# Two-layer block: routed experts and attention, then state-space and gated MLP

A Trainium2 kernel in raw Bass, and a series of changes to it. Each change is traced through the code, then its result is given.

The kernel runs in phases, each a `nc.Block()` in which every engine has its own instruction stream and all ordering between engines comes from semaphores. `layer0_attention` walks `N` = 32 head pairs with two buffer sets selected by `par`: while pair n is scored, the operands of the next pair are built in the other set. A score adds `K1` times `Q1` and `K2` times `Q2`, where `K1[DH:P]` repeats the rounded K and `Q2[0:DH]` repeats the rounded Q, so that the low parts meet their high partners; `Q2[DH:K2R]` carries the row maxima. `LIST` fixes the step at which TensorE issues each small product into the two `ps_x` banks, and `DVE_AT` fixes the step at which VectorE drains those marked "v". `x_ready`, `hi_done`, `xv_done` and `xa_done` count those products and reads, and `rounded` and `reads` turn a name into the count to wait for.

## The inputs

The reference program's inputs, by name, type and shape:

~~~text
L0_attn_X: float32 [4, 1024, 128]
L0_attn_W_qkv: float32 [128, 3072]
L0_attn_W_out: float32 [1024, 128]
L0_ffn_router_w: float32 [8, 128]
L0_ffn_w_fc: float32 [8, 512, 128]
L0_ffn_w_proj: float32 [8, 128, 512]
L0_ffn_shared_fc: float32 [512, 128]
L0_ffn_shared_proj: float32 [128, 512]
L1_attn_dt: float32 [64]
L1_attn_A: float32 [64]
L1_attn_Bmat: float32 [128, 64]
L1_attn_C: float32 [64, 128]
L1_attn_D: float32 [128]
L1_attn_norm_w: float32 [128]
L1_ffn_w_gate: float32 [352, 128]
L1_ffn_w_up: float32 [352, 128]
L1_ffn_w_down: float32 [128, 352]
~~~

## The kernel

This version passes the check below. Parts that the changes do not touch are left out, as marked.

~~~python
import concourse.bass as bass
from concourse import mybir
from contextlib import ExitStack
F32 = mybir.dt.float32
F32R = mybir.dt.float32r
U32 = mybir.dt.uint32
ALU = mybir.AluOpType
ACT = mybir.ActivationFunctionType
AX = mybir.AxisListType
B, T, D = 4, 1024, 128
NT = B * T
P = 128
TILES = NT // P
TPB = T // P
CH = 512
NCH = NT // CH
H, DH = 16, 64
PAIRS = H // 2
E, FF = 8, 512
NE = E + 1
FT = FF // P
S = 64
INNER = 352
IB = [(0, 128), (128, 128), (256, 96)]
BLK = 16
LN_EPS = 1e-5
RMS_EPS = 1e-6
def layer0_norm_and_router(nc, ctx, g):
# ... lines 29 to 72 left out
    with nc.Block() as block:
        @block.sync
        def _(sp):
            for b in range(B):
                sp.dma_start(x_tok[:, b * TPB:(b + 1) * TPB, :],
                             g.inp["X"][b].rearrange("(n p) d -> p n d", p=P)).then_inc(x_in[b], 16)
                if b == 0:
                    sp.dma_start(g.ident[:, :], g.inp["ident_d"]).then_inc(consts_in, 16)
                    sp.dma_start(rw_raw[:, :], g.inp["router_wT"]).then_inc(consts_in, 16)
                    sp.dma_start(iota8[:, :], g.inp["iota8_d"]).then_inc(consts_in, 16)
        @block.gpsimd
        def _(pool):
            nc.gpsimd.memset(mhalf[:, :], -0.5).then_inc(mh_done, 1)
            pool.wait_ge(mh_done, 1)
            for b in range(B):
                pool.wait_ge(dve, 5 * b + 5)
                nc.gpsimd.tensor_tensor(rstd[:, b, :], var[:, b, :], mhalf[:, :], ALU.pow).then_inc(rstd_done, 1)
        @block.scalar
        def _(act):
            for b in range(B):
                act.wait_ge(dve, 5 * b + 3)
                nc.scalar.activation(sq[:, b % 2], x_tok[:, b * TPB:(b + 1) * TPB, :],
                                     ACT.Square).then_inc(sq_done, 1)
                if b:
                    act.wait_ge(xt_ready, b)
                    nc.scalar.activation(g.xh[:, (b - 1) * T:b * T], ps_t[(b - 1) % 2][:, :],
                                         ACT.Copy).then_inc(hi_done, 1)
            act.wait_ge(xt_ready, B)
            nc.scalar.activation(g.xh[:, (B - 1) * T:B * T], ps_t[(B - 1) % 2][:, :], ACT.Copy).then_inc(hi_done, 1)
            act.wait_ge(gap_done, 1)
            nc.scalar.activation(ratio[:, :], gap[:, :], ACT.Exp).then_inc(ratio_done, 1)
            for q in range(TILES // 8):
                act.wait_ge(ct_ready, q + 1)
                nc.scalar.activation(g.combT[:, q * 2 * CH:(q + 1) * 2 * CH], ps_c[0:2 * NE, :],
                                     ACT.Copy).then_inc(ct_done, 1)
        @block.vector
        def _(v):
# ... lines 110 to 114 left out
            def lo(b):
                v.wait_ge(hi_done, b + 1)
                nc.vector.tensor_tensor(g.xl[:, b * T:(b + 1) * T], ps_t[b % 2][:, :],
                                        g.xh[:, b * T:(b + 1) * T].bitcast(F32), ALU.subtract).then_inc(lo_done, 1)
            for b in range(B):
# ... lines 120 to 122 left out
                v.wait_ge(dve, 5 * b + 1)
                nc.vector.tensor_scalar(neg_mean[:, b, :], sums[:, b, :], -1.0 / D, None, ALU.mult).then_inc(dve, 1)
                v.wait_ge(dve, 5 * b + 2)
                nc.vector.tensor_tensor(x, x, neg_mean[:, b, :].unsqueeze(2).to_broadcast([P, TPB, D]),
# ... lines 127 to 132 left out
                nc.vector.tensor_scalar(var[:, b, :], sums[:, b, :], 1.0 / D, LN_EPS,
                                        ALU.mult, ALU.add).then_inc(dve, 1)
                v.wait_ge(rstd_done, b + 1)
                nc.vector.tensor_tensor(x, x, rstd[:, b, :].unsqueeze(2).to_broadcast([P, TPB, D]),
                                        ALU.mult).then_inc(xn_done, 1)
            lo(B - 1)
            n = 0
            def step(ins):
                nonlocal n
                n += 1
# ... lines 143 to 169 left out
        def _(pe):
            pe.wait_ge(consts_in, 48)
            for b in range(B):
                pe.wait_ge(xn_done, b + 1)
                if b >= 2:
                    pe.wait_ge(lo_done, b - 1)
                for t in range(TPB):
                    ins = nc.tensor.transpose(ps_t[b % 2][:, t * P:(t + 1) * P], x_tok[:, b * TPB + t, :], g.ident[:, :])
                ins.then_inc(xt_ready, 1)
            pe.wait_ge(rw_done, 2)
            for t in range(TILES):
                if t % TPB == 0:
                    pe.wait_ge(lo_done, t // TPB + 1)
                tok = slice(t * P, (t + 1) * P)
                out = ps_lg[:, t * E:(t + 1) * E]
                nc.tensor.matmul(out, g.xh[:, tok], rw_hi[:, :], start=True, stop=False)
                nc.tensor.matmul(out, g.xh[:, tok], rw_lo[:, :], start=False, stop=False)
                ins = nc.tensor.matmul(out, g.xl[:, tok], rw_hi[:, :], start=False, stop=True)
            ins.then_inc(lg_ready, 1)
            pe.wait_ge(comb_done, g.comb_steps)
            for q in range(TILES // 8):
                if q:
                    pe.wait_ge(ct_done, q)
                for t in range(8):
                    ins = nc.tensor.transpose(ps_c[0:2 * NE, t * P:(t + 1) * P],
                                              comb_hl[:, q * 8 + t, :].bitcast(F32), g.ident[:, :])
                ins.then_inc(ct_ready, 1)
def layer0_experts(nc, ctx, g):
    sb, pb, sem = g.scope(ctx)
    KT = NE * FT
    LAG = 3
    NR, NH, NZ = 3, 4, 4
    NW = 2
# ... lines 203 to 236 left out
    with nc.Block() as block:
        @block.sync
        def _(sp):
            sp.dma_start(sel_raw[:, :], g.inp["sel_d"]).then_inc(sel_in, 16)
            for e in range(NE):
                if e >= NW:
                    sp.wait_ge(w_lo_done, 2 * (e - NW) + 2)
                sp.dma_start(up_raw[:, e % NW, :], g.inp["upT"][e]).then_inc(w_in[e], 16)
                sp.dma_start(dn_raw[:, e % NW, :], g.inp["dnT"][e]).then_inc(w_in[e], 16)
        @block.tensor
        def _(pe):
            pe.wait_ge(sel_done, 1)
            with pe.Fori(0, NCH) as c:
                chunk = bass.ds(c * CH, CH)
                def route(e):
                    nc.tensor.matmul(ps_cb[:, :], sel[:, e * P:(e + 1) * P], g.combT[:, chunk],
                                     start=True, stop=True).then_inc(cb_ready, 1)
                def up(k):
                    e, j = divmod(k, FT)
                    pe.wait_ge(w_lo_done, 2 * e + 1)
                    if k >= NZ:
                        pe.wait_ge(relu_done, c * KT + k - NZ + 1)
                    w = slice(j * P, (j + 1) * P)
                    z = ps_z[k % NZ][:, :]
                    nc.tensor.matmul(z, up_hi[:, e, w], g.xh[:, chunk], start=True, stop=False)
                    nc.tensor.matmul(z, up_hi[:, e, w], g.xl[:, chunk], start=False, stop=False)
                    nc.tensor.matmul(z, up_lo[:, e, w], g.xh[:, chunk], start=False, stop=True).then_inc(z_ready, 1)
                def down(k):
                    e, j = divmod(k, FT)
                    if j == 0:
                        pe.wait_ge(w_lo_done, 2 * e + 2)
                        if e >= 2:
                            pe.wait_ge(mix_done, c * NE + e - 1)
                    pe.wait_ge(lo_done, c * KT + k + 1)
                    w = slice(j * P, (j + 1) * P)
                    o = ps_o[e % 2][:, :]
                    nc.tensor.matmul(o, dn_hi[:, e, w], h_hi[:, k % NH, :], start=j == 0, stop=False)
                    nc.tensor.matmul(o, dn_lo[:, e, w], h_hi[:, k % NH, :], start=False, stop=False)
                    nc.tensor.matmul(o, dn_hi[:, e, w], h_lo[:, k % NH, :], start=False,
                                     stop=j == FT - 1).then_inc(down_done, 1)
                for k in range(KT + LAG):
                    if k < KT:
                        if k and k % FT == 0:
                            pe.wait_ge(cbs_done, c * NE + k // FT)
                        up(k)
                        if k % FT == 0:
                            route(k // FT)
                    if k >= LAG:
                        down(k - LAG)
        @block.scalar
        def _(act):
            act.wait_ge(sel_in, 16)
            nc.scalar.activation(sel[:, :], sel_raw[:, :], ACT.Copy).then_inc(sel_done, 1)
            for e in range(NE):
                act.wait_ge(w_in[e], 32)
                nc.scalar.activation(up_hi[:, e, :], up_raw[:, e % NW, :], ACT.Copy).then_inc(w_hi_done, 1)
                nc.scalar.activation(dn_hi[:, e, :], dn_raw[:, e % NW, :], ACT.Copy).then_inc(w_hi_done, 1)
            with act.Fori(0, NCH) as c:
                def high(k):
                    act.wait_ge(sq_done, c * KT + k + 1)
                    if k >= NH:
                        act.wait_ge(down_done, c * KT + k - NH + 1)
                    nc.scalar.activation(h_hi[:, k % NH, :], r2[:, k % NR, :], ACT.Copy).then_inc(hi_done, 1)
                for k in range(KT + 1):
                    if k < KT:
                        act.wait_ge(z_ready, c * KT + k + 1)
                        if k >= NR:
                            act.wait_ge(sq_done, c * KT + k - NR + 1)
                        nc.scalar.activation(r[:, k % NR, :], ps_z[k % NZ][:, :], ACT.Relu).then_inc(relu_done, 1)
                        if k % FT == 2:
                            e = k // FT
                            act.wait_ge(cb_ready, c * NE + e + 1)
                            if e >= 2:
                                act.wait_ge(mix_done, c * NE + e - 1)
                            nc.scalar.activation(cbs[:, e % 2, :], ps_cb[:, :], ACT.Copy).then_inc(cbs_done, 1)
                    if k >= 1:
                        high(k - 1)
                act.wait_ge(acc_done, (c + 1) * NE)
                nc.scalar.activation(g.gT[:, bass.ds(c * CH, CH)], acc[:, :], ACT.Silu).then_inc(g_done, 1)
        @block.gpsimd
        def _(pool):
            with pool.Fori(0, NCH) as c:
                for k in range(KT):
                    pool.wait_ge(relu_done, c * KT + k + 1)
                    if k >= NR:
                        pool.wait_ge(lo_done, c * KT + k - NR + 1)
                    nc.gpsimd.tensor_tensor(r2[:, k % NR, :], r[:, k % NR, :], r[:, k % NR, :],
                                            ALU.mult).then_inc(sq_done, 1)
        @block.vector
        def _(v):
            for e in range(NE):
                v.wait_ge(w_hi_done, 2 * e + 1)
                nc.vector.tensor_tensor(up_lo[:, e, :], up_raw[:, e % NW, :], up_hi[:, e, :].bitcast(F32),
                                        ALU.subtract).then_inc(w_lo_done, 1)
                v.wait_ge(w_hi_done, 2 * e + 2)
                nc.vector.tensor_tensor(dn_lo[:, e, :], dn_raw[:, e % NW, :], dn_hi[:, e, :].bitcast(F32),
                                        ALU.subtract).then_inc(w_lo_done, 1)
            nc.vector.memset(tmp[:, 0:1], 0.0).then_inc(g_done, 1)
            with v.Fori(0, NCH) as c:
                def mix(e):
                    v.wait_ge(down_done, c * KT + (e + 1) * FT)
                    v.wait_ge(cbs_done, c * NE + e + 1)
                    if e == 0:
                        v.wait_ge(g_done, c + 1)
                        nc.vector.tensor_tensor(acc[:, :], ps_o[0][:, :], cbs[:, 0, :], ALU.mult).then_inc(mix_done, 1)
                        v.wait_ge(mix_done, c * NE + 1)
                        v.sem_inc(acc_done, 1)
                    else:
                        if e >= 2:
                            v.wait_ge(acc_done, c * NE + e)
                        nc.vector.tensor_tensor(tmp[:, :], ps_o[e % 2][:, :], cbs[:, e % 2, :],
                                                ALU.mult).then_inc(mix_done, 1)
                        v.wait_ge(mix_done, c * NE + e + 1)
                        nc.vector.tensor_tensor(acc[:, :], acc[:, :], tmp[:, :], ALU.add).then_inc(acc_done, 1)
                for k in range(KT + 1):
                    if k < KT:
                        v.wait_ge(hi_done, c * KT + k + 1)
                        nc.vector.tensor_tensor(h_lo[:, k % NH, :], r2[:, k % NR, :], h_hi[:, k % NH, :].bitcast(F32),
                                                ALU.subtract).then_inc(lo_done, 1)
                    e = (k - FT - LAG) // FT
                    if k >= FT + LAG and (k - FT - LAG) % FT == 1:
                        mix(e)
                mix(NE - 1)
def layer0_attention(nc, ctx, g):
    sb, pb, sem = g.scope(ctx)
    N = B * PAIRS
    KT = T // P
    STEPS = 2 * KT
    CK = 2 * STEPS
    SCALE = DH ** -0.5
    NM = 8
    K2R = DH + NM
    NPR = 8
    HALVES = 16
    PER_STEP = HALVES // KT
    EARLY = 2
    COPIED = 4 * 16
    PARTS = 4
    ADDS = 2 * (KT - 1)
    ADD0 = 8
    qkv = sb("qkv_raw", [P, PAIRS, 3, 2 * DH], F32)
    wout = sb("wout_raw", [P, PAIRS, D], F32)
    w_hi = sb("w_hi", [P, 3, 2 * DH], F32R)
    w_lo = sb("w_lo", [P, 3, 2 * DH], F32R)
    wo = [sb(f"wo{i}", [P, D], F32) for i in range(2)]
    Q1 = [[sb(f"Q1_{p}{x}", [P, T], F32R) for x in range(2)] for p in range(2)]
    Q2 = [[sb(f"Q2_{p}{x}", [K2R, T], F32R) for x in range(2)] for p in range(2)]
    K1 = [[sb(f"K1_{p}{x}", [P, T], F32R) for x in range(2)] for p in range(2)]
    K2 = [[sb(f"K2_{p}{x}", [K2R, T], F32R) for x in range(2)] for p in range(2)]
    vT = sb("vT", [P, T], F32)
    V = [sb(f"V{p}", [P, KT, 2 * DH], F32) for p in range(2)]
    probs = sb("probs", [P, NPR, CH], F32)
    psum_k = [[sb(f"psum_k{h}{x}", [P, CH], F32) for x in range(2)] for h in range(2)]
    rden = sb("rden", [P, CH], F32)
    attn = sb("attn", [P, CH], F32)
    mxh = sb("mxh", [P, NM, 2], F32)
    mx = sb("mx", [P, NM], F32)
    mask = sb("mask", [K2R, 2, CH], F32)
    ones = sb("ones", [P, DH], F32)
    warm = sb("warm", [P, 1], F32)
    ps_s = [pb(f"ps_s{i}", [P, CH]) for i in range(2)]
    ps_m = [pb(f"ps_m{i}", [P, CH]) for i in range(2)]
    ps_v = [pb(f"ps_v{i}", [P, CH]) for i in range(2)]
    ps_x = [pb(f"ps_x{i}", [P, CH]) for i in range(2)]
    w_in = sem("attn_w_in")
    preset = sem("preset")
    w_staged = sem("w_staged")
    wlo_staged = sem("wlo_staged")
    s_ready = sem("s_ready")
    p_done = sem("p_done")
    pv_done = sem("pv_done")
    add_done = sem("add_done")
    m_ready = sem("m_ready")
    m_done = sem("m_done")
    mx_done = sem("mx_done")
    q2_done = sem("q2_done")
    x_ready = sem("x_ready")
    hi_done = sem("qk_hi_done")
    k_copied = sem("k_copied")
    q_copied = sem("q_copied")
    xa_done = sem("xa_done")
    xv_done = sem("xv_done")
    attn_done = sem("attn_done")
    LIST = [("K0", 0, "v"), ("K1", 1, "v"), ("den1", 2, "v"), ("Q0", 3, "v"), ("max1", 6, "v"), ("out1", 7, "v"),
            ("Q1", 8, "v"), ("V0", 9, "a"), ("den0", 10, "v"), ("V1", 11, "a"), ("VT0", 13, "a"), ("max0", 14, "v"),
            ("out0", 14, "v"), ("VT1", 15, "a")]
    FIRST = ["K0", "K1", "Q0", "Q1", "V0", "V1", "VT0", "max0", "VT1"]
    DVE_AT = {1: ["K0"], 2: ["K1"], 3: ["rec1 0", "rec1 1"], 4: ["Q0"], 5: ["rec1 2", "rec1 3"], 6: ["attn1"],
              7: ["max1"], 8: ["out1"], 9: ["Q1"], 11: ["rec0 0", "rec0 1"], 12: ["rec0 2", "rec0 3"], 13: ["attn0"],
              15: ["max0", "out0"]}
    LAST = ["den1", "out1"]
    PLACE = {name: i for i, (name, _, _) in enumerate(LIST)}
    STEP = {t: [name for name, step, _ in LIST if step == t] for t in range(STEPS)}
    READER = {name: r for name, _, r in LIST}
    PER = {c: sum(r == c for r in READER.values()) for c in "av"}
    AHEAD = {c: sum(READER[n] == c for n in FIRST) for c in "av"}
    READ = {"a": xa_done, "v": xv_done}
    def nth(n, name):
        if n is N:
            return N * len(LIST) + len(FIRST) + LAST.index(name) + 1
        return FIRST.index(name) + 1 if n is None else n * len(LIST) + len(FIRST) + PLACE[name] + 1
    def reads(n, name):
        c = READER[name]
        if n is None:
            return sum(READER[k] == c for k in FIRST[:FIRST.index(name) + 1])
        if n is N:
            return N * PER[c] + AHEAD[c] + LAST.index(name) + 1
        return n * PER[c] + AHEAD[c] + sum(r == c for _, _, r in LIST[:PLACE[name] + 1])
    def rounded(n, name):
        names = FIRST if n is None else [k for k, _, _ in LIST]
        upto = sum(k[0] in "KQ" for k in names[:names.index(name) + 1])
        return upto if n is None else n * 4 + 4 + upto
# ... lines 449 to 451 left out
    def added(t):
        hf, kt = divmod(t, KT)
        return hf * ADDS + 2 * max(kt, 1)
    def half_rows(t):
        unit, at = divmod(t + KT + EARLY, KT)
        return unit, range(at * PER_STEP, (at + 1) * PER_STEP)
    def pairs(eng):
        with eng.Fori(0, N // 2) as i:
            for par in range(2):
                yield i * 2 + par, par
    with nc.Block() as block:
        @block.sync
        def _(sp):
            sp.dma_start(qkv[:, :, :, :], g.inp["qkv_d"]).then_inc(w_in, 16)
            sp.dma_start(wout[:, :, :], g.inp["wout_d"]).then_inc(w_in, 16)
            sp.dma_start(mask[DH:K2R, :, :], g.inp["mask_d"]).then_inc(w_in, 16)
            def copies(n, par):
                for name in ("K0", "K1", "Q0", "Q1"):
                    sp.wait_ge(hi_done, rounded(n, name))
                    cols = slice(int(name[1]) * CH, (int(name[1]) + 1) * CH)
                    for x in range(2):
                        if name[0] == "K":
                            sp.dma_start(K1[par][x][DH:P, cols].bitcast(F32), K1[par][x][0:DH, cols].bitcast(F32)).then_inc(k_copied, 16)
                        else:
                            sp.dma_start(Q2[par][x][0:DH, cols].bitcast(F32), Q1[par][x][0:DH, cols].bitcast(F32)).then_inc(q_copied, 16)
            copies(None, 0)
            for n, par in pairs(sp):
                copies(n, 1 - par)
            sp.wait_ge(k_copied, COPIED * (N + 1))
            sp.wait_ge(q_copied, COPIED * (N + 1))
        @block.tensor
        def _(pe):
            def other(n, par, name, b):
                o = bank(n, name)
                if n is None:
                    i = FIRST.index(name)
                    if i >= 2:
                        pe.wait_ge(READ[READER[FIRST[i - 2]]], reads(n, FIRST[i - 2]))
                elif n is N:
                    pe.wait_ge(xa_done, N * PER["a"] + AHEAD["a"])
                    pe.wait_ge(xv_done, N * PER["v"] + AHEAD["v"])
                elif PLACE[name] >= 2:
                    before = LIST[PLACE[name] - 2][0]
                    pe.wait_ge(READ[READER[before]], reads(n, before))
                elif name == "K0":
                    pe.wait_ge(xv_done, n * PER["v"] + AHEAD["v"])
                else:
                    pe.wait_ge(xa_done, n * PER["a"] + AHEAD["a"])
                if name[0] in "KQ" or name in ("V0", "V1"):
                    c = "QKV".index(name[0])
                    tok = bass.ds(b * T + int(name[1]) * CH, CH)
                    if name == "K0":
                        pe.wait_ge(w_staged, 1 if n is None else n + 2)
                        pe.wait_ge(wlo_staged, 1 if n is None else n + 2)
                    nc.tensor.matmul(o[:, :], w_hi[:, c, :], g.xh[:, tok], start=True, stop=False)
                    nc.tensor.matmul(o[:, :], w_hi[:, c, :], g.xl[:, tok], start=False, stop=False)
                    ins = nc.tensor.matmul(o[:, :], w_lo[:, c, :], g.xh[:, tok], start=False, stop=True)
                elif name in ("VT0", "VT1"):
                    pe.wait_ge(xa_done, reads(n, "V" + name[2]))
                    for t in range(CH // P):
                        col = int(name[2]) * CH + t * P
                        ins = nc.tensor.transpose(o[:, t * P:(t + 1) * P], vT[:, col:col + P], g.ident[:, :])
                elif name in ("max0", "max1"):
                    unit = 0 if n is None else n * 2 + (1 if name == "max1" else 2)
                    pe.wait_ge(mx_done, unit + 1)
                    ins = nc.tensor.matmul(o[DH:K2R, 0:P], mx[:, :], g.ident[:, :], start=True, stop=True)
                elif name in ("den0", "den1"):
                    hf = int(name[3])
                    pe.wait_ge(add_done, ADD0 + n * 2 * ADDS + (0 if hf else ADDS))
                    for x in range(2):
                        rows = slice(x * DH, (x + 1) * DH)
                        ins = nc.tensor.matmul(o[rows, :], ones[:, :], psum_k[hf][x][:, :], start=True, stop=True)
                else:
                    hf = int(name[3])
                    pe.wait_ge(attn_done, n * 2 + (1 if hf else 2))
                    ins = nc.tensor.matmul(o[:, :], wo[1 - par if hf else par][:, :], attn[:, :], start=True, stop=True)
                ins.then_inc(x_ready, 1)
            def half_row(unit, i, par, hf):
                x, t, kh = i // 8, i // 2 % 4, i % 2
                if not (isinstance(unit, int) and unit * HALVES + i < 2):
                    pe.wait_ge(m_done, unit * HALVES + i - 1)
                q = hf * CH + t * P
                nc.tensor.matmul(ps_m[i % 2][:, :], Q1[par][x][:, q:q + P], K1[par][x][:, kh * CH:(kh + 1) * CH],
                                 start=True, stop=True).then_inc(m_ready, 1)
            def values(n, par, t):
                hf, kt = divmod(t, KT)
                for x in range(2):
                    k = 2 * t + x
                    pe.wait_ge(p_done, n * CK + k + 1)
                    rows = slice(x * DH, (x + 1) * DH)
                    nc.tensor.matmul(ps_v[hf][rows, :], V[par][:, kt, rows], probs[:, k % NPR, :],
                                     start=kt == 0, stop=kt == KT - 1).then_inc(pv_done, 1)
            pe.wait_ge(preset, 3)
            for name in FIRST:
                if name == "max0":
                    pe.wait_ge(xv_done, reads(None, "Q1"))
                    pe.wait_ge(k_copied, COPIED)
                    for i in range(HALVES):
                        half_row(0, i, 0, 0)
                other(None, 0, name, 0)
            for i in range(EARLY * PER_STEP):
                half_row(1, i, 0, 1)
            for x in range(2):
                nc.tensor.matmul(ps_v[1][x * DH:(x + 1) * DH, :], ones[:, :], probs[:, x, :], start=True, stop=True)
            for n, par in pairs(pe):
                b = (n + 1) // PAIRS % B
                for t in range(STEPS):
                    hf, kt = divmod(t, KT)
                    keys, qs = slice(kt * P, (kt + 1) * P), slice(hf * CH, (hf + 1) * CH)
                    if t == 0:
                        pe.wait_ge(q_copied, COPIED * (n + 1))
                    if kt == 0:
                        pe.wait_ge(q2_done, n * 4 + 2 * hf + 2)
                    if t == KT - EARLY:
                        pe.wait_ge(xv_done, reads(n, "Q0"))
                        pe.wait_ge(k_copied, COPIED * (n + 2))
                    if t == STEPS - EARLY:
                        pe.wait_ge(xv_done, reads(n, "Q1"))
                    unit, halves = half_rows(t)
                    for x in range(2):
                        if t:
                            pe.wait_ge(p_done, n * CK + 2 * t + x - 1)
                        nc.tensor.matmul(ps_s[x][:, :], K1[par][x][:, keys], Q1[par][x][:, qs], start=True, stop=False)
                        nc.tensor.matmul(ps_s[x][:, :], K2[par][x][:, keys], Q2[par][x][:, qs],
                                         start=False, stop=True).then_inc(s_ready, 1)
                        half_row(n * 2 + unit, halves[x], par if unit == 1 else 1 - par, unit % 2)
                    for name in STEP[t]:
                        other(n, par, name, b)
                    if t >= 3 and t % 2:
                        values(n, par, t - 3)
                        values(n, par, t - 2)
                values(n, par, STEPS - 2)
                values(n, par, STEPS - 1)
            for name in LAST:
                other(N, 0, name, 0)
        @block.scalar
        def _(act):
            def stage(n, par):
                nc.scalar.activation(wo[1 - par][:, :], wout[:, bass.ds((n + 1) % PAIRS, 1), :].rearrange("p a d -> p (a d)"), ACT.Copy)
                nc.scalar.activation(w_hi[:, :, :].rearrange("p c d -> p (c d)"),
                                     qkv[:, bass.ds((n + 2) % PAIRS, 1), :, :].rearrange("p a c d -> p (a c d)"),
                                     ACT.Copy).then_inc(w_staged, 1)
            def read(n, name, par):
                if READER[name] == "v" and name[0] not in "KQ":
                    return
                o = bank(n, name)
                act.wait_ge(x_ready, nth(n, name))
                if name[0] in "KQ":
                    cols = slice(int(name[1]) * CH, (int(name[1]) + 1) * CH)
                    for x in range(2):
                        rows = o[x * DH:(x + 1) * DH, :]
                        ins = nc.scalar.activation((K1 if name[0] == "K" else Q1)[par][x][0:DH, cols], rows, ACT.Copy)
                    ins.then_inc(hi_done, 1)
                elif name in ("V0", "V1"):
                    cols = slice(int(name[1]) * CH, (int(name[1]) + 1) * CH)
                    nc.scalar.activation(vT[:, cols], o[:, :], ACT.Copy).then_inc(xa_done, 1)
                elif name in ("VT0", "VT1"):
                    half = int(name[2])
                    tiles = V[par][:, 4 * half:4 * half + 4, :].rearrange("p t d -> p (t d)")
                    nc.scalar.activation(tiles, o[:, :], ACT.Copy).then_inc(xa_done, 1)
            act.wait_ge(preset, 3)
            nc.scalar.activation(warm[:, :], ones[:, 0:1], ACT.Exp)
            act.wait_ge(w_in, 48)
            nc.scalar.activation(wo[0][:, :], wout[:, 0, :], ACT.Copy)
            nc.scalar.activation(wo[1][:, :], wout[:, 1, :], ACT.Copy)
            nc.scalar.activation(w_hi[:, :, :], qkv[:, 0, :, :], ACT.Copy).then_inc(w_staged, 1)
            for name in FIRST:
                read(None, name, 0)
                if name == "V1":
                    nc.scalar.activation(w_hi[:, :, :], qkv[:, 1, :, :], ACT.Copy).then_inc(w_staged, 1)
            for n, par in pairs(act):
                for t in range(STEPS):
                    for x in range(2):
                        k = 2 * t + x
                        act.wait_ge(s_ready, n * CK + k + 1)
                        if x == 0:
                            if t >= 4:
                                act.wait_ge(add_done, ADD0 + n * 2 * ADDS + added(t - 4))
                                act.wait_ge(pv_done, n * CK + 2 * (t - 4) + 2)
                            else:
                                act.wait_ge(add_done, ADD0 + n * 2 * ADDS + added(t + STEPS - 4) - 2 * ADDS)
                        nc.scalar.activation(probs[:, k % NPR, :], ps_s[x][:, :], ACT.Exp, scale=SCALE).then_inc(p_done, 1)
                    for name in STEP[t]:
                        read(n, name, 1 - par)
                    if t == 12:
                        stage(n, par)
        @block.gpsimd
        def _(pool):
            def rest(src):
                nc.gpsimd.tensor_tensor(w_lo[:, :, :].rearrange("p c d -> p (c d)"), src,
                                        w_hi[:, :, :].rearrange("p c d -> p (c d)").bitcast(F32),
                                        ALU.subtract).then_inc(wlo_staged, 1)
            nc.gpsimd.memset(probs[:, :, :], 0.0).then_inc(preset, 1)
            nc.gpsimd.memset(ones[:, :], 1.0).then_inc(preset, 1)
            for x in range(2):
                nc.gpsimd.memset(psum_k[1][x][:, :], 1.0).then_inc(add_done, 1)
            pool.sem_inc(add_done, ADD0 - 6)
            pool.wait_ge(w_staged, 1)
            rest(qkv[:, 0, :, :].rearrange("p c d -> p (c d)"))
            pool.wait_ge(w_staged, 2)
            rest(qkv[:, 1, :, :].rearrange("p c d -> p (c d)"))
            for n, par in pairs(pool):
                for t in range(STEPS):
                    hf, kt = divmod(t, KT)
                    if kt == 1:
                        pool.wait_ge(x_ready, nth(n, "den1") if hf else nth(n, "den0") - len(LIST))
                    if kt:
                        for x in range(2):
                            k = 2 * t + x
                            pool.wait_ge(p_done, n * CK + k + 1)
                            if kt > 1:
                                pool.wait_ge(add_done, ADD0 + n * 2 * ADDS + hf * ADDS + 2 * (kt - 2) + x + 1)
                            acc = psum_k[hf][x][:, :]
                            nc.gpsimd.tensor_tensor(acc, probs[:, (k - 2) % NPR, :] if kt == 1 else acc,
                                                    probs[:, k % NPR, :], ALU.add).then_inc(add_done, 1)
                    if t == 12:
                        pool.wait_ge(w_staged, n + 3)
                        rest(qkv[:, bass.ds((n + 2) % PAIRS, 1), :, :].rearrange("p a c d -> p (a c d)"))
        @block.vector
        def _(v):
            def half_max(unit, i):
# ... lines 673 to 676 left out
                if i == HALVES - 1:
                    v.wait_ge(m_done, unit * HALVES + HALVES)
                    nc.vector.tensor_reduce(mx[:, :], mxh[:, :, :], AX.X, ALU.max).then_inc(mx_done, 1)
            def inverse(n, hf, part):
                name = f"den{hf}"
                cols = slice(part * P, (part + 1) * P)
                v.wait_ge(x_ready, nth(n, name))
                ins = nc.vector.reciprocal(rden[:, cols], bank(n, name)[:, cols])
                if part == PARTS - 1:
                    ins.then_inc(xv_done, 1)
            def normalise(n, hf):
                v.wait_ge(xv_done, reads(n, f"den{hf}"))
                if hf == 0:
                    v.wait_ge(pv_done, n * CK + CK // 2)
                nc.vector.tensor_tensor(attn[:, :], ps_v[hf][:, :], rden[:, :], ALU.mult).then_inc(attn_done, 1)
            def read(n, name, par):
                if READER[name] != "v":
                    return
                o = bank(n, name)
                if name[0] in "KQ":
                    v.wait_ge(hi_done, rounded(n, name))
                    cols = slice(int(name[1]) * CH, (int(name[1]) + 1) * CH)
                    for x in range(2):
                        hi = K1 if name[0] == "K" else Q1
                        low = K2[par][x][0:DH, cols] if name[0] == "K" else Q1[par][x][DH:P, cols]
                        ins = nc.vector.tensor_tensor(low, o[x * DH:(x + 1) * DH, :], hi[par][x][0:DH, cols].bitcast(F32), ALU.subtract)
                    ins.then_inc(xv_done, 1)
                elif name[:3] == "max":
                    hf = int(name[3])
                    v.wait_ge(x_ready, nth(n, name))
                    for x in range(2):
                        ins = nc.vector.tensor_tensor(
                            Q2[1 - par if hf else par][x][DH:K2R, hf * CH:(hf + 1) * CH].rearrange("p (j q) -> p j q", j=4),
                            o[DH:K2R, 0:P].unsqueeze(1).to_broadcast([NM, 4, P]),
                            mask[DH:K2R, x, :].rearrange("p (j q) -> p j q", j=4), ALU.mult)
                        ins.then_inc(q2_done, 1)
                    v.wait_ge(q2_done, 2 if n is None else n * 4 + (4 if hf else 6))
                    v.sem_inc(xv_done, 1)
                else:
                    unit = n * 2 + (B * PAIRS * 2 - 1 if name == "out1" else 0)
                    v.wait_ge(x_ready, nth(n, name))
                    pair = unit // 2 % N
                    tok = bass.ds(pair // PAIRS * T + int(name[3]) * CH, CH)
                    nc.vector.tensor_tensor(g.sT[:, tok], o[:, :], g.sT[:, tok], ALU.add).then_inc(xv_done, 1)
            nc.vector.memset(g.sT[:, :], 0.0).then_inc(preset, 1)
            v.wait_ge(w_in, 48)
            for p in range(2):
                for x in range(2):
                    nc.vector.memset(K2[p][x][DH:K2R, :].bitcast(F32), 1.0).then_inc(add_done, 1)
            for name in FIRST:
                if name == "max0":
# ... lines 728 to 748 left out
QS = 8
MAGIC = 1.5 * 2.0 ** 22
# ... lines 751 to 775 left out
def layer1(nc, ctx, g):
    sb, pb, sem = g.scope(ctx)
    TC = CH // P
    NBX = TC * D // BLK
    NBI = INNER // BLK
    HT = TC // 2
    HALF = T // CH
    PER = 3 * QS
    LAST = NCH - 1
# ... lines 785 to 880 left out
    stored = sem("stored")
    def rows(b):
        return slice(b * TPB, (b + 1) * TPB)
    def blocks(ap):
        return ap.rearrange("p (n k) -> p n k", k=BLK)
# ... lines 886 to 894 left out
    def first(c):
        return isinstance(c, int) and c == 0
    def last(c):
        return isinstance(c, int) and c == LAST
    def no_result(c):
        return isinstance(c, int) and c < 2
    def no_input(c):
        return isinstance(c, int) and c >= LAST - 1
    def steps_before(c):
        return 4 * QS + c * PER - (QS if last(c) else 0)
    X_END, A_END, B_END = 2 * QS - 1, 2 * QS, 3 * QS
    with nc.Block() as block:
        @block.sync
        def _(sp):
            sp.wait_ge(w_zero, 1)
            for k, w in enumerate((g.inp["w_gate_d"], g.inp["w_up_d"])):
                for j, (lo, n) in enumerate(IB):
                    sp.dma_start(w_gu[0:n, 3 * k + j, :], w[lo:lo + n, :]).then_inc(w_in, 16)
            sp.dma_start(w_dn[:, :], g.inp["w_down_d"]).then_inc(w_in, 16)
            for b in range(B):
                sp.dma_start(x1[:, rows(b), :], g.inp["X"][b].rearrange("(n p) d -> p n d", p=P)).then_inc(x_in[b], 16)
                if b == 0:
                    for dst, src in ((bmat, g.inp["Bmat_d"]), (cmat, g.inp["C_d"]), (dcol, g.inp["D_d"]), (nw, g.inp["norm_w_d"]), (dt, g.inp["dt_d"]), (acol, g.inp["A_d"])):
                        sp.dma_start(dst[:, :], src).then_inc(c_in, 16)
            with sp.Fori(0, NCH) as c:
                sp.wait_ge(o_done, c + 1)
                dst = g.out[bass.ds(c // HALF, 1), bass.ds(c % HALF * CH, CH), :].rearrange("a (n p) d -> p (a n) d", p=P)
                sp.dma_start(dst, out_t[:, :, :]).then_inc(stored, 16)
            sp.wait_ge(stored, 16 * NCH + 1)
        @block.gpsimd
        def _(pool):
# ... lines 926 to 928 left out
            for b in range(B):
                tok = slice(b * T, (b + 1) * T)
                nc.gpsimd.tensor_tensor(g.sT[:, tok], g.sT[:, tok], g.gT[:, tok], ALU.mult).then_inc(pr_done, 1)
            def scaled(out, q):
                s, _, val, _ = q
# ... lines 934 to 940 left out
            for b in range(B):
# ... lines 942 to 947 left out
                pool.wait_ge(rstd_step, 5 * b + 1)
                nc.gpsimd.tensor_tensor(m, v, r, ALU.mult).then_inc(rstd_step, 1)
                pool.wait_ge(rstd_step, 5 * b + 2)
                nc.gpsimd.tensor_tensor(m, m, r, ALU.mult).then_inc(rstd_step, 1)
                pool.wait_ge(rstd_step, 5 * b + 3)
                nc.gpsimd.tensor_tensor(m, m, eps[:, :], ALU.add).then_inc(rstd_step, 1)
                pool.wait_ge(rstd_step, 5 * b + 4)
                nc.gpsimd.tensor_tensor(rrms[:, b % 2, :], m, mhalf[:, :], ALU.pow).then_inc(rstd_step, 1)
            def gated(c):
# ... lines 957 to 959 left out
                if not first(c):
                    pool.wait_ge(o_ready, c)
                nc.gpsimd.tensor_tensor(pr2[:, :], g.sT[:, bass.ds(c * CH, CH)], g1[:, :], ALU.mult).then_inc(pr2_done, 1)
            def hidden(c, half):
                for t in range(half * HT, (half + 1) * HT):
                    pool.wait_ge(sg_done, c * TC + t + 1)
                    nc.gpsimd.tensor_tensor(h[:, bass.ds(c % 2, 1), t, :].rearrange("p a i -> p (a i)"),
                                            sg[:, t % 2, :], up[:, t % 2, :], ALU.mult).then_inc(h_done, 1)
            def quantised_input(c, end):
                pool.wait_ge(q_step, end)
# ... lines 970 to 991 left out
        def _(act):
            act.wait_ge(c_in, 6 * 16)
            nc.scalar.activation(et[:, :], dt[:, :], ACT.Exp, scale=-1.0).then_inc(et_done, 1)
            act.wait_ge(dts_done, 1)
            nc.scalar.activation(decay[:, :], decay[:, :], ACT.Exp).then_inc(a_done, 1)
            act.wait_ge(wT_ready, 1)
            for k in range(2):
# ... lines 999 to 1094 left out
            def input_rows(c):
                return xn[:, bass.ds(c * TC, TC), :].rearrange("p t (n k) -> p (t n) k", k=BLK)
# ... lines 1097 to 1236 left out
class Shared:
    def __init__(self, nc):
        self.nc = nc
    def scope(self, ctx):
        nc = self.nc
        def sb(name, shape, dt):
            return ctx.enter_context(nc.sbuf_tensor(name, shape, dt))
        def pb(name, shape):
            return ctx.enter_context(nc.psum_tensor(name, shape, F32))
        def sem(name):
            return ctx.enter_context(nc.semaphore(name))
# ... lines 1248 to 1272 left out
def layouts(np, a):
# ... lines 1274 to 1284 left out
    return {
# ... lines 1286 to 1295 left out
        "dt_d": c(np.tile(a["L1_attn_dt"], 2).reshape(P, 1)),
        "A_d": c(np.tile(a["L1_attn_A"], 2).reshape(P, 1)),
# ... lines 1298 to 1305 left out
def kernel(**inputs):
# ... lines 1307 to 1311 left out
    for name, value in layouts(np, {k: np.asarray(v) for k, v in inputs.items()}).items():
        arrays[f"in_{name}"] = value
        args[name] = nc.dram_tensor(f"in_{name}", value.shape, mybir.dt.from_np(value.dtype), kind="ExternalInput").ap()
    out = nc.dram_tensor("out_x", (B, T, D), F32, kind="ExternalOutput").ap()
# ... lines 1316 to 1319 left out
~~~

## The check

Each version is built for the chip and then run in the instruction-level simulator with its race detector on. The run must end, and the outputs must be finite and agree with the reference within bounds. A version can fail by a data race (a PSUM bank conflict among them), a semaphore race, a deadlock, NaN or inf, wrong values, a read of memory that it has not written, or a refusal by the build. The simulator fills memory that was never written with NaN and refuses most reads of bytes that still belong to an earlier tile.

## Change 1, to the kernel above

~~~diff
--- before.py
+++ after.py
@@ -370,7 +370,6 @@
     HALVES = 16
     PER_STEP = HALVES // KT
     EARLY = 2
-    COPIED = 4 * 16
     PARTS = 4
     ADDS = 2 * (KT - 1)
     ADD0 = 8
@@ -412,21 +411,19 @@
     q2_done = sem("q2_done")
     x_ready = sem("x_ready")
     hi_done = sem("qk_hi_done")
-    k_copied = sem("k_copied")
-    q_copied = sem("q_copied")
     xa_done = sem("xa_done")
     xv_done = sem("xv_done")
     attn_done = sem("attn_done")
-    LIST = [("K0", 0, "v"), ("K1", 1, "v"), ("den1", 2, "v"), ("Q0", 3, "v"), ("max1", 6, "v"), ("out1", 7, "v"),
-            ("Q1", 8, "v"), ("V0", 9, "a"), ("den0", 10, "v"), ("V1", 11, "a"), ("VT0", 13, "a"), ("max0", 14, "v"),
-            ("out0", 14, "v"), ("VT1", 15, "a")]
+    LIST = [("K0", 0, "v"), ("K1", 1, "v"), ("den1", 2, "v"), ("Q0", 4, "v"), ("out1", 5, "v"), ("max1", 6, "v"),
+            ("Q1", 7, "v"), ("V0", 8, "a"), ("den0", 9, "v"), ("V1", 10, "a"), ("VT0", 12, "a"), ("out0", 13, "v"),
+            ("max0", 14, "v"), ("VT1", 15, "a")]
     FIRST = ["K0", "K1", "Q0", "Q1", "V0", "V1", "VT0", "max0", "VT1"]
-    DVE_AT = {1: ["K0"], 2: ["K1"], 3: ["rec1 0", "rec1 1"], 4: ["Q0"], 5: ["rec1 2", "rec1 3"], 6: ["attn1"],
-              7: ["max1"], 8: ["out1"], 9: ["Q1"], 11: ["rec0 0", "rec0 1"], 12: ["rec0 2", "rec0 3"], 13: ["attn0"],
-              15: ["max0", "out0"]}
+    DVE_AT = {1: ["K0"], 2: ["K1"], 3: ["rec1 0", "rec1 1"], 4: ["rec1 2", "rec1 3", "attn1"], 5: ["Q0"], 6: ["out1"],
+              7: ["max1"], 8: ["Q1"], 10: ["rec0 0", "rec0 1"], 11: ["rec0 2", "rec0 3"], 12: ["attn0"], 14: ["out0"],
+              15: ["max0"]}
     LAST = ["den1", "out1"]
     PLACE = {name: i for i, (name, _, _) in enumerate(LIST)}
-    STEP = {t: [name for name, step, _ in LIST if step == t] for t in range(STEPS)}
+    STEP = {step: name for name, step, _ in LIST}
     READER = {name: r for name, _, r in LIST}
     PER = {c: sum(r == c for r in READER.values()) for c in "av"}
     AHEAD = {c: sum(READER[n] == c for n in FIRST) for c in "av"}
@@ -465,20 +462,6 @@
             sp.dma_start(qkv[:, :, :, :], g.inp["qkv_d"]).then_inc(w_in, 16)
             sp.dma_start(wout[:, :, :], g.inp["wout_d"]).then_inc(w_in, 16)
             sp.dma_start(mask[DH:K2R, :, :], g.inp["mask_d"]).then_inc(w_in, 16)
-            def copies(n, par):
-                for name in ("K0", "K1", "Q0", "Q1"):
-                    sp.wait_ge(hi_done, rounded(n, name))
-                    cols = slice(int(name[1]) * CH, (int(name[1]) + 1) * CH)
-                    for x in range(2):
-                        if name[0] == "K":
-                            sp.dma_start(K1[par][x][DH:P, cols].bitcast(F32), K1[par][x][0:DH, cols].bitcast(F32)).then_inc(k_copied, 16)
-                        else:
-                            sp.dma_start(Q2[par][x][0:DH, cols].bitcast(F32), Q1[par][x][0:DH, cols].bitcast(F32)).then_inc(q_copied, 16)
-            copies(None, 0)
-            for n, par in pairs(sp):
-                copies(n, 1 - par)
-            sp.wait_ge(k_copied, COPIED * (N + 1))
-            sp.wait_ge(q_copied, COPIED * (N + 1))
         @block.tensor
         def _(pe):
             def other(n, par, name, b):
@@ -545,7 +528,6 @@
             for name in FIRST:
                 if name == "max0":
                     pe.wait_ge(xv_done, reads(None, "Q1"))
-                    pe.wait_ge(k_copied, COPIED)
                     for i in range(HALVES):
                         half_row(0, i, 0, 0)
                 other(None, 0, name, 0)
@@ -558,13 +540,10 @@
                 for t in range(STEPS):
                     hf, kt = divmod(t, KT)
                     keys, qs = slice(kt * P, (kt + 1) * P), slice(hf * CH, (hf + 1) * CH)
-                    if t == 0:
-                        pe.wait_ge(q_copied, COPIED * (n + 1))
                     if kt == 0:
                         pe.wait_ge(q2_done, n * 4 + 2 * hf + 2)
                     if t == KT - EARLY:
                         pe.wait_ge(xv_done, reads(n, "Q0"))
-                        pe.wait_ge(k_copied, COPIED * (n + 2))
                     if t == STEPS - EARLY:
                         pe.wait_ge(xv_done, reads(n, "Q1"))
                     unit, halves = half_rows(t)
@@ -575,8 +554,8 @@
                         nc.tensor.matmul(ps_s[x][:, :], K2[par][x][:, keys], Q2[par][x][:, qs],
                                          start=False, stop=True).then_inc(s_ready, 1)
                         half_row(n * 2 + unit, halves[x], par if unit == 1 else 1 - par, unit % 2)
-                    for name in STEP[t]:
-                        other(n, par, name, b)
+                    if t in STEP:
+                        other(n, par, STEP[t], b)
                     if t >= 3 and t % 2:
                         values(n, par, t - 3)
                         values(n, par, t - 2)
@@ -600,7 +579,12 @@
                     cols = slice(int(name[1]) * CH, (int(name[1]) + 1) * CH)
                     for x in range(2):
                         rows = o[x * DH:(x + 1) * DH, :]
-                        ins = nc.scalar.activation((K1 if name[0] == "K" else Q1)[par][x][0:DH, cols], rows, ACT.Copy)
+                        if name[0] == "K":
+                            nc.scalar.activation(K1[par][x][0:DH, cols], rows, ACT.Copy)
+                            ins = nc.scalar.activation(K1[par][x][DH:P, cols], rows, ACT.Copy)
+                        else:
+                            nc.scalar.activation(Q1[par][x][0:DH, cols], rows, ACT.Copy)
+                            ins = nc.scalar.activation(Q2[par][x][0:DH, cols], rows, ACT.Copy)
                     ins.then_inc(hi_done, 1)
                 elif name in ("V0", "V1"):
                     cols = slice(int(name[1]) * CH, (int(name[1]) + 1) * CH)
@@ -609,8 +593,6 @@
                     half = int(name[2])
                     tiles = V[par][:, 4 * half:4 * half + 4, :].rearrange("p t d -> p (t d)")
                     nc.scalar.activation(tiles, o[:, :], ACT.Copy).then_inc(xa_done, 1)
-            act.wait_ge(preset, 3)
-            nc.scalar.activation(warm[:, :], ones[:, 0:1], ACT.Exp)
             act.wait_ge(w_in, 48)
             nc.scalar.activation(wo[0][:, :], wout[:, 0, :], ACT.Copy)
             nc.scalar.activation(wo[1][:, :], wout[:, 1, :], ACT.Copy)
@@ -631,7 +613,8 @@
                             else:
                                 act.wait_ge(add_done, ADD0 + n * 2 * ADDS + added(t + STEPS - 4) - 2 * ADDS)
                         nc.scalar.activation(probs[:, k % NPR, :], ps_s[x][:, :], ACT.Exp, scale=SCALE).then_inc(p_done, 1)
-                    for name in STEP[t]:
+                    if t in STEP:
+                        name = STEP[t]
                         read(n, name, 1 - par)
                     if t == 12:
                         stage(n, par)
~~~

The change replaces the DMA copies into `K1[DH:P]` and `Q2[0:DH]` with ScalarE copies from PSUM, drops `k_copied`, `q_copied` and the `warm` activation, and reorders `LIST` and `DVE_AT`. Two things are to be checked: whether the remaining waits order every TensorE read of those rows after the new writes, and whether `DVE_AT` drains the banks in the order `LIST` and `reads` count.

ScalarE's `read` now issues four activations per K or Q block, and `ins.then_inc(hi_done, 1)` sits on the fourth. Its queue is strict FIFO (the Trainium skill, PSUM page). VectorE subtracts after `v.wait_ge(hi_done, rounded(n, name))` and then raises `xv_done`. TensorE waits for `reads(None, "Q1")`, which is 4, before the first `half_row`, for `reads(n, "Q0")` at step 6 and for `reads(n, "Q1")` at step 14. Each read of `K1[DH:P]` and `Q2[0:DH]` therefore follows its write. Overwrites follow `x_ready`, which TensorE raises behind the old buffer's matmuls. ScalarE's dropped `preset` wait is covered by TensorE's own, ahead of every `x_ready` and `s_ready`.

`LIST` names its "v" entries K0, K1, den1, Q0, out1, max1, Q1, den0, out0, max0. `DVE_AT` raises `xv_done` at steps 1, 2, 4, 5, 6, 7, 8, 11, 14, 15 for those ten in that order, so each `reads` count is its own name's increment. A bank is drained before its next user: den1 at 4 for out1 at 5, den0 at 11 for VT0 at 12. The fourteen steps differ, so `STEP` loses no name.

Verdict: it passes the check.

Result: the version passed the check.

## Change 2, on top of change 1

~~~diff
--- before.py
+++ after.py
@@ -392,7 +392,6 @@
     mx = sb("mx", [P, NM], F32)
     mask = sb("mask", [K2R, 2, CH], F32)
     ones = sb("ones", [P, DH], F32)
-    warm = sb("warm", [P, 1], F32)
     ps_s = [pb(f"ps_s{i}", [P, CH]) for i in range(2)]
     ps_m = [pb(f"ps_m{i}", [P, CH]) for i in range(2)]
     ps_v = [pb(f"ps_v{i}", [P, CH]) for i in range(2)]
@@ -579,12 +578,7 @@
                     cols = slice(int(name[1]) * CH, (int(name[1]) + 1) * CH)
                     for x in range(2):
                         rows = o[x * DH:(x + 1) * DH, :]
-                        if name[0] == "K":
-                            nc.scalar.activation(K1[par][x][0:DH, cols], rows, ACT.Copy)
-                            ins = nc.scalar.activation(K1[par][x][DH:P, cols], rows, ACT.Copy)
-                        else:
-                            nc.scalar.activation(Q1[par][x][0:DH, cols], rows, ACT.Copy)
-                            ins = nc.scalar.activation(Q2[par][x][0:DH, cols], rows, ACT.Copy)
+                        ins = nc.scalar.activation((K1 if name[0] == "K" else Q1)[par][x][0:DH, cols], rows, ACT.Copy)
                     ins.then_inc(hi_done, 1)
                 elif name in ("V0", "V1"):
                     cols = slice(int(name[1]) * CH, (int(name[1]) + 1) * CH)
~~~

The change deletes the `warm` buffer and makes ScalarE's `read` write each K or Q block once, into rows `0:DH` of `K1` or `Q1`. Two things are to be checked: whether rows `DH:P` of `K1` and `0:DH` of `Q2` are written before TensorE reads them, and whether `hi_done` still counts one increment per block as `rounded` expects.

In the version it starts from, the sync block holds only three loads, of `qkv`, `wout` and `mask`, and ScalarE's `read` is what fills the duplicate rows. For a K or Q block that function now writes `K1[par][x][0:DH, cols]` or `Q1[par][x][0:DH, cols]` and nothing else. VectorE writes `Q1[par][x][DH:P, cols]`, `K2[par][x][0:DH, cols]` and rows `DH:K2R` of `K2` and `Q2`. No instruction is left that writes `K1` rows 64 to 127 or `Q2` rows 0 to 63.

`ins` is now the second of two activations and still raises `hi_done` once per block, so the four prologue blocks bring it to 4, as `rounded(None, "Q1")` expects. The counts hold, so nothing stalls: VectorE raises `xv_done` to 4 and TensorE passes `pe.wait_ge(xv_done, reads(None, "Q1"))`.

The next matmul is `half_row(0, 0, 0, 0)`. Its operand `K1[par][x][:, kh * CH:(kh + 1) * CH]` is all 128 partitions of `K1[0][0]`, columns 0 to 511, and half of them were never written. The rows of `Q2` have the same fault, but scores first read them at step 0 of the loop, after this matmul.

Verdict: it reads memory that it has not written, or goes out of bounds.

Result: the version read memory that it had not written, or went out of bounds.

~~~text
RuntimeError: Attempt to read data for sbuf tensor K1_00 (id: 64) accessed memory that's potentially conflicting with
  - up_lo (line 1220, 
~~~

## Change 3, to the kernel above

~~~diff
--- before.py
+++ after.py
@@ -600,7 +600,12 @@
                     cols = slice(int(name[1]) * CH, (int(name[1]) + 1) * CH)
                     for x in range(2):
                         rows = o[x * DH:(x + 1) * DH, :]
-                        ins = nc.scalar.activation((K1 if name[0] == "K" else Q1)[par][x][0:DH, cols], rows, ACT.Copy)
+                        if name[0] == "K":
+                            nc.scalar.activation(K1[par][x][0:DH, cols], rows, ACT.Copy)
+                            ins = nc.scalar.activation(K1[par][x][DH:P, cols], rows, ACT.Copy)
+                        else:
+                            nc.scalar.activation(Q1[par][x][0:DH, cols], rows, ACT.Copy)
+                            ins = nc.scalar.activation(Q2[par][x][0:DH, cols], rows, ACT.Copy)
                     ins.then_inc(hi_done, 1)
                 elif name in ("V0", "V1"):
                     cols = slice(int(name[1]) * CH, (int(name[1]) + 1) * CH)
~~~

The change makes ScalarE's `read` also write `K1[DH:P]` and `Q2[0:DH]` from PSUM, while the DMAs of `copies` into the same rows stay. Two things are to be checked: whether `hi_done` and `rounded` order each DMA after the ScalarE write of the same bytes, and whether each ScalarE write comes after the earlier DMA and TensorE reads of that buffer.

ScalarE's four activations per block write rows `0:DH` and the duplicate rows for x = 0, then for x = 1, and `ins.then_inc(hi_done, 1)` stays on the last. The count is still one per block, and the queue is strict FIFO (the Trainium skill, PSUM page). In `copies`, `sp.wait_ge(hi_done, rounded(n, name))` precedes both DMAs of that block. Each DMA thus starts after ScalarE has written the same bytes, and stores the same values there again.

ScalarE next writes a `K1` or `Q2` set two pairs later, after `act.wait_ge(x_ready, nth(n, name))`. From n = 2 on, the K copies into the set that pair n overwrites were issued in pair n - 2, where TensorE waited at step 6 for `k_copied` of 64 * n, the sum of all K copies so far. For n = 1 they were the prologue's, awaited before its first `half_row`. Its Q copies were awaited at step 0 of pair n - 1, with `q_copied` of 64 * n.

The scores that read the set belong to pair n - 1. TensorE issues them before pair n's K0 product, and matmuls complete in program order (the Trainium skill, TensorE page). `x_ready` therefore follows both the DMAs and the reads.

Verdict: it passes the check.

Result: the version passed the check.

## Change 4, to the kernel above

~~~diff
--- before.py
+++ after.py
@@ -545,7 +545,6 @@
             for name in FIRST:
                 if name == "max0":
                     pe.wait_ge(xv_done, reads(None, "Q1"))
-                    pe.wait_ge(k_copied, COPIED)
                     for i in range(HALVES):
                         half_row(0, i, 0, 0)
                 other(None, 0, name, 0)
~~~

The change removes TensorE's wait for `k_copied` to reach `COPIED` before the first sixteen `half_row` calls of the prologue. Two things are to be checked: whether another wait orders the `half_row` reads of `K1[0][x]` rows `DH:P` after the DMAs that fill them, and whether the remaining `k_copied` waits in the loop still cover the copies that their own reads need.

`copies(None, 0)` on the sync engine waits for `hi_done` of 1 and then starts the DMA from `K1[0][0][0:DH, 0:512]` into rows `DH:P`, with `k_copied` as its completion count. The prologue's `half_row(0, 0, 0, 0)` reads `K1[0][0]` over all 128 partitions in columns 0 to 511, so it reads those bytes. Directly before it TensorE now has only `pe.wait_ge(xv_done, reads(None, "Q1"))`, a count of 4, and none of its earlier waits in this block names `k_copied`. VectorE raises that count after `v.wait_ge(hi_done, rounded(n, name))`, and it never waits for `k_copied`. The DMA and the VectorE subtraction both start from `hi_done`, and neither is ordered against the other. A DMA's data is known to have landed once its full completion count is reached (the Trainium skill, DMA page), and TensorE has no wait here that shows this, so the matmul races with the write and can multiply stale rows.

In the loop, `pe.wait_ge(k_copied, COPIED * (n + 2))` at step 6 asks for 128 in pair 0. That covers the half rows of the next pair and everything later. Pair 0's scores at steps 0 to 5 also read `K1[0]` ahead of it, behind a `q_copied` wait, but the prologue's `half_row` is issued first.

Verdict: it fails with a data race.

Result: the version failed with a data race.

~~~text
RaceCondition: Single-core race (core 0)
READ(K1_00) without proper synchronization with prior op WRITE(K1_00) that updates k_copied to 16, but this READ only waited on k_copied >= 0. The prior op is SDMA packets on HWDGE queue of SP (qSPDynamicHW) engines 0,1,2,3,4,5,6,7,8,9,10,11,12,13,14,15 (#29 on engine 0).
Prior Instruction I-1800 :  SP DMACopy wait:S[qk_hi_done]>=1 out=[dt.float32@K1_00_set+65536:[[1024, 64], [1, 512]]] in=[dt.float32@K1_00_set:[[1024, 64], [1, 512]]] queue=qSPDynamicHW mode=Copy oob_is_err=True cce_op=AluOpType.bypass single_packet=False ant_dge_precooked=False  update:S[k_copied]+=16
[cut]
~~~
